# A change to a kernel

A Trainium2 kernel in raw Bass. Each change is traced through the code before it is run; then its result is given, and at the end why.

## The inputs

The reference program's inputs, by name, type and shape:

~~~text
x: float32 [2048, 64]
adj: int32 [2048, 2048]
L0_gnn_Qw: float32 [64, 512]
L0_gnn_Qb: float32 [512]
L0_gnn_Kw: float32 [64, 512]
L0_gnn_Kb: float32 [512]
L0_gnn_Vw: float32 [64, 512]
L0_gnn_Vb: float32 [512]
L0_gnn_a: float32 [8, 1024, 8]
L0_gnn_Pw: float32 [512, 64]
L0_gnn_Pb: float32 [64]
L1_gnn_w_k: float32 [64, 8]
L1_gnn_w_q: float32 [64, 8]
L2_gnn_W: float32 [64, 64]
L2_gnn_a: float32 [128, 1]
~~~

## The kernel

This version passes the check below. Parts that the changes do not touch are left out, as marked.

~~~python
import math
from contextlib import ExitStack
import concourse.bass as bass
from concourse import mybir
P = 128
ALU = mybir.AluOpType
ACT = mybir.ActivationFunctionType
AX = mybir.AxisListType
F32 = mybir.dt.float32
BF16 = mybir.dt.bfloat16
U8 = mybir.dt.uint8
I32 = mybir.dt.int32
LN_EPS = 1e-5
NORM_EPS = 1e-12
BALL_EPS = 1e-7
# ... lines 16 to 19 left out
def gnn_stack(nc, x_d, adj_d, Qw, Qb, Kw, Kb, Vw, Vb, a_rel, Pw, Pb, w_k, w_q, W2, a2, out_d):
    N, D = x_d.shape
    NT = N // P
# ... lines 23 to 27 left out
    HALF = 512
    TW = 2 * HALF
    NB = N // TW
    PARTS = 3
    DA = D + 1
    DX = D + 2
    RING = 16
    BLOCKS = N // HALF
# ... lines 36 to 39 left out
    BLKS = 4
    NINE = PARTS * PARTS
    STAGED = 16
    TB = HALF // P
# ... lines 44 to 48 left out
    with ctx:
# ... lines 50 to 56 left out
        work = sb("work", [P, NT, D])
        ident = sb("ident", [P, P])
# ... lines 59 to 61 left out
        stat = sb("stat", [P, 8, NT])
        small = sb("small", [P, 64])
# ... lines 64 to 73 left out
        at = [0]
        def part(n, shape=None):
            v = big[:, at[0]:at[0] + n]
            at[0] += n
            return v
# ... lines 79 to 100 left out
        at[0] = 0
        wload = part(3 * DM).rearrange("p (w n) -> p w n", w=3)[0:DA, :, :]
        wv = outT[0:DA, 2, 2 * HALF:2 * HALF + DM]
        slot_l, slot_r = [outT[:, 2, 2 * HALF + DM + n * NT * SW // 2:2 * HALF + DM + (n + 1) * NT * SW // 2].bitcast(BF16)
                          .rearrange("p (t r) -> p t r", r=SW) for n in range(2)]
        wide_l, wide_r = [outT[:, 1, n * N // 2:(n + 1) * N // 2].bitcast(BF16).rearrange("p (t g r) -> p t g r", t=NT, r=SW)
                          for n in range(2)]
        wT = part(3 * DC * DA).rearrange("p (w c n) -> p w c n", w=3, c=DC)
        pw = part(DC * D).rearrange("p (c n) -> p c n", c=DC)
        assert at[0] <= H // 2 * N
# ... lines 111 to 114 left out
        at[0] = H // 2 * N
        w2ring = part(W2R * N).rearrange("p (r n) -> p r n", r=W2R)
        assert at[0] <= NT * N
        adj_r = ring.rearrange("p r n -> p (r n)").bitcast(BF16).rearrange("p (r n) -> p r n", n=N)
        ADJ_HOME = [adj_r[:, r, :] for r in range(FIRST)] + [outT[:, 3, r * N // 2:(r + 1) * N // 2].bitcast(BF16) for r in range(2)] + \
            [vrow[:, 1, r * N // 2:(r + 1) * N // 2].bitcast(BF16) for r in range(2)] + \
            [work[:, :, :].rearrange("p t d -> p (t d)").bitcast(BF16),
             h[:, :, :].rearrange("p t d -> p (t d)")[:, 0:N // 2].bitcast(BF16)]
# ... lines 123 to 129 left out
        spare = [vrow[:, n // 2, n % 2 * TW:(n % 2 + 1) * TW] for n in range(4)]
        sq1, sq2, yr = [spare[n].rearrange("p (t d) -> p t d", t=NT) for n in range(3)]
        cent = arel[0:D, :, :, :].rearrange("p r c h -> p (r c h)")
        GROUPS = slice(0, NT - TB), slice(NT - TB, NT)
        y_mean, y_prod = small[:, 24:24 + NT], small[:, 8:8 + NT]
# ... lines 135 to 139 left out
        wflat = work[:, :, :].rearrange("p t d -> p (t d)")
        yflat = y[:, :, :].rearrange("p t d -> p (t d)")
        hT2 = hT[:, 0:N // 2]
# ... lines 143 to 146 left out
        k_slot = hT[:, N // 2:N // 2 + NT * E2 // 4].bitcast(BF16).rearrange("p (t e) -> p t e", t=NT // 2)
        yT = hT
        v2 = y[:, :, :]
        den_t = y[:, :, :].rearrange("p t d -> p (t d)").rearrange("p (b n) -> p b n", b=2)
        Y = [y[:, :, :], h[:, :, 0:D], y[:, :, :], h[:, :, 0:D]]
        APPS = len(Y)
        at[0] = 0
        lhs3 = part(N)
        rden = part(N)
        rdis = part(N)
        NW = 8
        wA = part(NW * HALF).rearrange("p (r n) -> p r n", r=NW)
        wB = part(NW * HALF).rearrange("p (r n) -> p r n", r=NW)
        wC = part(NW * HALF).rearrange("p (r n) -> p r n", r=NW)
        wD = part(NW * HALF).rearrange("p (r n) -> p r n", r=NW)
# ... lines 162 to 169 stand in the diff
        split_d = nc.dram_tensor("split_scratch", [NQ, PARTS, N], BF16, kind="Internal").ap()
        m_d = nc.dram_tensor("max_scratch", [H, N], F32, kind="Internal").ap()
        den_d = nc.dram_tensor("den_scratch", [H * BLOCKS, 4, HALF], F32, kind="Internal").ap()
        rden_d = nc.dram_tensor("rden_scratch", [H * BLOCKS, HALF], F32, kind="Internal").ap()
        names = """x_in w_in a_in l12_in staged0 staged1 vrow_in0 vrow_in1 vrow2 rows_out out_done ids ids2
            ones dve_chain adj_turned adj_copied ln_var ln_std h_ready h_turned hT_ready
            w_turned w_copied wa_done wall_ready s_done mx_done mx_read mxrow mxb tab_in tab_ready split_ready
            split_turned split_copied m_turned m_copied m_out vw_done vw_ready vp_done vp_read vals_done vals_read slots_built slots_turned slots_in v_scaled
# ... lines 178 to 186 stand in the diff
        staged = [s["staged0"], s["staged1"]]
        vrow_in = [s["vrow_in0"], s["vrow_in1"]]
        rrow_in = [s["rrow_in0"], s["rrow_in1"]]
        def bc(v, n=D):
            return v.unsqueeze(2).to_broadcast([P, NT, n])
        TILES0 = H * PER_HEAD
        BY_ROW = H * BLOCKS - 2
        UNITS = TILES0 // 4 * 3
# ... lines 195 to 212 left out
        def _(sp):
            sp.dma_start(x[:, :, :], x_d.rearrange("(t p) d -> p t d", p=P)).then_inc(s["x_in"], 16)
            for n, (w, b) in enumerate(((Qw, Qb), (Kw, Kb), (Vw, Vb))):
                sp.dma_start(wload[0:D, n, :], w).then_inc(s["w_in"], 16)
                sp.dma_start(wload[D:DA, n, :], b.rearrange("(o n) -> o n", o=1)).then_inc(s["w_in"], 16)
# ... lines 218 to 231 left out
            def stage_row(head):
                sp.dma_start(vrow[:, head % 2, :], m_d[head:head + 1, :].to_broadcast([P, N])).then_inc(vrow_in[head % 2], 16)
            def stage_rows(head, q):
                b, g, w = head % 2, q // 2, q % 2
                r0 = 32 * g + NINE * w
                sp.dma_start(op_l[r0:r0 + NINE, b, :],
                             split_d[(2 + w) * H + head, :, :].unsqueeze(1).to_broadcast([PARTS, PARTS, N]))\
                    .then_inc(staged[b], 16)
                sp.dma_start(op_r[r0:r0 + NINE, b, :],
                             split_d[w * H + head, :, :].unsqueeze(0).to_broadcast([PARTS, PARTS, N]))\
                    .then_inc(staged[b], 16)
            def stage_slot(n, c):
                head, q = (n + BLOCKS + 1) // BLOCKS, (n + 1) % BLOCKS * 3 + c
                if 2 <= head < H:
                    if q == 0:
                        stage_row(head)
                    elif q < 9:
# ... lines 249 to 275 left out
            sp.wait_ge(s["out_done"], 16)
        PROLOGUE = [("w", 0), ("fold", 0), ("hT", 0), ("vw", 0), ("s", 0), ("adj", 0), ("adj", 1), ("max", 0), ("adj", 2),
                    ("max", 1), ("value", 0), ("adj", 3), ("value", 1), ("adj", 4), ("tab", 0), ("value", 2), ("adj", 5),
                    ("value", 3), ("adj", 6), ("adj", 7), ("split", 0), ("slots", 0)]
        TILES1 = [(2 * jp + w, b) for jp in range(NT // 2) for b in range(NB) for w in range(2)]
        n1 = len(TILES1)
        def diagonal(jt):
            return (jt, jt // TB, jt % TB, TB)
# ... lines 284 to 295 stand in the diff
            for jt, c, b0, b1 in TILES3[k]:
                yield at * P, jt, c, b0 * P, (b1 - b0) * P
                at += b1 - b0
        def mirrors(k):
            for at, jt, c, i0, width in pieces(k):
                skip = P if c == jt // TB else 0
                if width > skip:
                    yield at + skip, jt, c * TB + (i0 + skip) // P, (width - skip) // P
        FINAL = {}
        for k in range(n3):
            for n, (at, jt, c, i0, width) in enumerate(pieces(k)):
                FINAL[c] = (k, 0, n)
            for n, (at, jt, ib, blocks) in enumerate(mirrors(k)):
                FINAL[jt // TB] = (k, 1, n)
        LAG_T, LAG_M, LAG_S = 4, 5, 6
# ... lines 311 to 313 left out
        def _(pool):
            pool.memset(ident[:, :], 0.0).then_inc(s["ids"], 1)
            pool.memset(identb[:, :], 0.0).then_inc(s["ids"], 1)
            pool.wait_ge(s["ids"], 2)
            for m in (ident, identb):
# ... lines 319 to 337 left out
            def normalise(n):
# ... lines 339 to 341 left out
                dst = accT[:, i0:i0 + HALF] if n < BLOCKS else blk[:, n % BLKS, :]
                pool.tensor_tensor(dst, blk[:, n % BLKS, :], rrow[:, n % 2, :], ALU.mult).then_inc(s["normed"], 1)
# ... lines 344 to 364 left out
            pool.tensor_tensor(h[:, :, 0:D], yr, bc(y_mean), ALU.subtract).then_inc(s["h_copied"], 1)
# ... lines 366 to 368 left out
            pool.tensor_tensor(h[:, :, 0:D], h[:, :, 0:D], bc(stat[:, 2, :]), ALU.mult).then_inc(s["h_copied"], 1)
# ... lines 370 to 374 left out
                                     k_part[:, c, w, :, :, 0:E]).then_inc(s["k_slots"], 1)
            pool.tensor_tensor(x[:, :, :], work[:, :, :], bc(stat[:, 7, :]), ALU.add).then_inc(s["x_back"], 1)
            for k in range(n3 + 1):
                if k < n3:
                    u = k % NW
                    pool.wait_ge(s["logs"], 2 * k + 2)
                    pool.tensor_tensor(wB[:, u, :], wB[:, u, :], wA[:, u, :], ALU.subtract).then_inc(s["ratio"], 1)
                if k >= 1:
# ... lines 383 to 395 stand in the diff
            def link(ins):
                chain[0] += 1
                ins.then_inc(s["dve_chain"], 1)
                dve.wait_ge(s["dve_chain"], chain[0])
            def ts(out, in_, s1, s2, o0, o1=None):
                if o1 is None:
                    return dve.tensor_scalar(out, in_, s1, None, o0)
                return dve.tensor_scalar(out, in_, s1, s2, o0, o1)
            def tt(out, a, b, op):
                return dve.tensor_tensor(out, a, b, op)
            roots = [0]
            def root(dst, var, of=slice(0, NT)):
                ts(stat[:, 4, of], var, 1.0, None, ALU.mult).then_inc(s["ln_var"], 1)
                roots[0] += 1
                dve.wait_ge(s["ln_std"], roots[0])
                link(dve.reciprocal(stat[:, 6, of], stat[:, 5, of]))
                link(tt(stat[:, 6, of], stat[:, 6, of], var, ALU.mult))
                link(tt(stat[:, 6, of], stat[:, 6, of], stat[:, 5, of], ALU.add))
                link(ts(stat[:, 6, of], stat[:, 6, of], 0.5, None, ALU.mult))
                link(dve.reciprocal(dst, stat[:, 6, of]))
            def center(v):
                link(dve.reduce_sum(stat[:, 0, :], v, AX.X))
                link(dve.scalar_tensor_tensor(work[:, :, :], bc(stat[:, 0, :]), -1.0 / D, v, ALU.mult, ALU.add))
            def sum_squares(dst, v, scratch):
                link(tt(scratch, v, v, ALU.mult))
                link(dve.reduce_sum(dst, scratch, AX.X))
            def layer_norm_of(of, signal):
                n = of.stop - of.start
                link(dve.reduce_sum(stat[:, 0, of], x[:, of, :], AX.X))
                link(dve.scalar_tensor_tensor(work[:, of, :], stat[:, 0, of].unsqueeze(2).to_broadcast([P, n, D]), -1.0 / D,
                                              x[:, of, :], ALU.mult, ALU.add))
                link(tt(h[:, of, 0:D], work[:, of, :], work[:, of, :], ALU.mult))
                link(dve.reduce_sum(stat[:, 1, of], h[:, of, 0:D], AX.X))
                link(ts(stat[:, 1, of], stat[:, 1, of], 1.0 / D, LN_EPS, ALU.mult, ALU.add))
                root(stat[:, 2, of], stat[:, 1, of], of)
                dve.scalar_tensor_tensor(h[:, of, 0:D], work[:, of, :], 0.0,
                                         stat[:, 2, of].unsqueeze(2).to_broadcast([P, n, D]), ALU.max, ALU.mult)\
                    .then_inc(s[signal], 1)
            def layer_norm(signal=None):
                center(x[:, :, :])
                sum_squares(stat[:, 1, :], work[:, :, :], h[:, :, 0:D])
                link(ts(stat[:, 1, :], stat[:, 1, :], 1.0 / D, LN_EPS, ALU.mult, ALU.add))
                root(stat[:, 2, :], stat[:, 1, :])
                r = dve.scalar_tensor_tensor(h[:, :, 0:D], work[:, :, :], 0.0, bc(stat[:, 2, :]), ALU.max, ALU.mult)
# ... lines 440 to 443 left out
            def split3(src, rem, dst):
                link(dve.tensor_copy(dst[:, :, 0, :], src))
                link(tt(rem, src, dst[:, :, 0, :], ALU.subtract))
                link(dve.tensor_copy(dst[:, :, 1, :], rem))
                link(tt(rem, rem, dst[:, :, 1, :], ALU.subtract))
                dve.tensor_copy(dst[:, :, 2, :], rem).then_inc(s["split_ready"], 1)
            def copy_h(n, rows):
                dve.wait_ge(s["h_turned"], n)
                dve.tensor_copy(hT[0:rows, 0:N // 2], ps[0:rows, 0:2, :].rearrange("p b n -> p (b n)"))\
                    .then_inc(s["hT_ready"], 1)
            dve.memset(h[:, :, D:DA], 1.0)
            dve.wait_ge(s["x_in"], 16)
            layer_norm("h_ready")
            copy_h(1, DA)
            dve.wait_ge(s["wa_done"], 1)
            dve.tensor_copy(wall[:, :], ps[0:DA, 7, 0:NQ]).then_inc(s["wall_ready"], 1)
            dve.wait_ge(s["vw_done"], 1)
            for w in range(2):
                r = dve.tensor_copy(wv.rearrange("p (c w d) -> p w c d", w=2, d=D)[:, w, :, :],
                                    ps[0:DA, 5 + w, 0:DC * D].rearrange("p (c d) -> p c d", d=D))
# ... lines 464 to 467 left out
            dve.reduce_max(small[:, 0:RH], s_nat[:, RH:2 * RH, :], AX.X).then_inc(s["mx_done"], 1)
            dve.wait_ge(s["mx_read"], 1)
            link(dve.reduce_max(small[0:RH, 20:21], ps[0:RH, 7, 0:P], AX.X))
            ts(small[0:RH, 24:24 + RH], ident[0:RH, 0:RH], small[0:RH, 20:21], None, ALU.mult).then_inc(s["mxrow"], 1)
# ... lines 472 to 485 left out
            ts(etab[:, 3 * RH:3 * RH + H, :], m_nat[:, 0:H, :], ROW_CAP, None, ALU.min).then_inc(s["tab_in"], 1)
# ... lines 487 to 500 left out
            for dst, src in ((wide_l, slot_l), (wide_r, slot_r)):
                dve.tensor_copy(dst, src.unsqueeze(2).to_broadcast([P, NT, P // SW, SW])).then_inc(s["slots_built"], 1)
# ... lines 503 to 515 left out
            def reciprocal_row(n):
# ... lines 517 to 519 left out
                dve.reciprocal(rden0[:, b, :], rden0[:, 2 + b, :]).then_inc(s["rden_ready"], 1)
# ... lines 521 to 533 left out
            dve.reduce_sum(fold2[:, DA:DX], ident[:, 0:P:32], AX.X).then_inc(s["fold_ready"], 1)
# ... lines 535 to 559 left out
            def add_rows(n):
# ... lines 561 to 571 left out
                ts(yr[:, of, :], work[:, of, :], 0.0, None, ALU.max).then_inc(s["relu_ready"], 1)
# ... lines 573 to 586 left out
            ts(y_mean, stat[:, 0, :], 1.0 / D, None, ALU.mult).then_inc(s["means"], 1)
# ... lines 588 to 598 left out
            dve.tensor_copy(w2c[:, D:DX], ps[0:D, 5, 5 * D:5 * D + 2]).then_inc(s["wall_ready"], 1)
# ... lines 600 to 616 left out
            dve.reduce_max(small[:, 0:2], stat[:, 0:2, :].rearrange("p a t -> p (a t)").rearrange("p (t w) -> p w t", w=2),
                           AX.X).then_inc(s["mx_done"], 1)
            dve.wait_ge(s["big_ready"], 1)
            link(dve.reduce_max(small[0:1, 2:4], ps[0:1, 6, 0:2 * P].rearrange("p (w n) -> p w n", w=2), AX.X))
            tt(small[0:1, 4:5], small[0:1, 2:3], small[0:1, 3:4], ALU.mult).then_inc(s["big_b"], 1)
# ... lines 622 to 624 left out
            dve.tensor_copy(kT[0:E2, 0:TW], psb[0:E2, 2, :]).then_inc(s["kq_ready"], 1)
            dve.wait_ge(s["big_s"], 1)
            ts(small[:, 6:7], ps[:, 6, 2 * P:2 * P + 1], -1.0, None, ALU.mult).then_inc(s["big_bias"], 1)
            for k in range(n1):
# ... lines 629 to 631 left out
                tt(e, e, mask[:, jt, b * TW:(b + 1) * TW], ALU.mult).then_inc(s["e_masked"], 1)
# ... lines 633 to 655 left out
            for c in range(BLOCKS):
                of = slice(c * TB, (c + 1) * TB)
                take_y(APPS - 1, c)
                dve.wait_ge(s["y_ready"], (APPS - 1) * BLOCKS + c + 1)
# ... lines 660 to 664 left out
            dve.reduce_max(small[:, 0:1], s2v[:, 1, :], AX.X).then_inc(s["mx_done"], 1)
            dve.wait_ge(s["mx_read"], 2)
            dve.reduce_max(small[0:1, 20:21], ps[0:1, 4, 3 * P:4 * P], AX.X).then_inc(s["mxrow"], 1)
# ... lines 668 to 671 left out
            ts(tab2[:, 2, :], s2v[:, 1, :], SLOPE, None, ALU.mult).then_inc(s["tab_in"], 1)
            dve.wait_ge(s["tab_ready"], 2)
            tt(v2.rearrange("p (b t) d -> p b t d", b=BLOCKS), wh[:, :, :, 0:D],
               tab2[:, 2, :].rearrange("p (b t) -> p b t", b=BLOCKS).unsqueeze(3).to_broadcast([P, BLOCKS, TB, D]), ALU.mult)\
                .then_inc(s["wh_ready"], 1)
            def join_halves(c):
                dve.wait_ge(s["half2_out"], c + 1)
                dve.tensor_tensor(out2T[0:D, c * HALF:(c + 1) * HALF], ps[0:D, c, :], half2[0:D, c, :], ALU.add)\
                    .then_inc(s["acc2_out"], 1)
            for b in range(NB):
                dve.wait_ge(s["vrow2"], 2 * b + 2)
                for jt in range(NT):
                    if jt >= W2R:
                        dve.wait_ge(s["denned2"], b * NT // 2 + (jt - W2R) // 4 * 2 + 2)
# ... lines 686 to 688 left out
                    dve.scalar_tensor_tensor(w2ring[:, jt % W2R, b * TW:(b + 1) * TW], vrow2[:, b * TW:(b + 1) * TW],
                                             tab2[:, 1, jt:jt + 1], mask[:, jt, b * TW:(b + 1) * TW], ALU.max, ALU.mult)\
                        .then_inc(s["gated"], 1)
            join_halves(2)
            join_halves(3)
            dve.wait_ge(s["den2_turned"], 2)
            link(dve.reduce_sum(stat[:, 2, :], ps[:, 4:8, :].rearrange("p b (t w r) -> p (b t) w r", w=4, r=32)[:, :, :, 0], AX.X))
            link(dve.reciprocal(stat[:, 3, :], stat[:, 2, :]))
            dve.wait_ge(s["out_turned"], 2)
            link(tt(y[:, :, :], ps[:, 0:2, :].rearrange("p b (t d) -> p (b t) d", d=D), bc(stat[:, 3, :]), ALU.mult))
            ts(work[:, :, :], y[:, :, :], 0.0, None, ALU.min).then_inc(s["x2"], 1)
            link(dve.scalar_tensor_tensor(x[:, :, :], y[:, :, :], 0.0, x[:, :, :], ALU.max, ALU.add))
            dve.wait_ge(s["x2"], 2)
            link(dve.scalar_tensor_tensor(x[:, :, :], work[:, :, :], 1.0, x[:, :, :], ALU.subtract, ALU.add))
            layer_norm("h3_ready")
            dve.wait_ge(s["h3_ready"], 1)
            link(tt(work[:, :, :], h[:, :, 0:D], h[:, :, 0:D], ALU.mult))
            link(dve.reduce_sum(h[:, :, DA:DX].rearrange("p t o -> p (t o)"), work[:, :, :], AX.X))
            for v in range(2):
                dve.memset(g3[:, v, :, D + v:D + v + 1], 1.0)
                r = dve.tensor_copy(g3[:, v, :, D + 1 - v:D + 2 - v], h[:, :, DA:DX])
            r.then_inc(s["h_ready"], 1)
            for dst, bank, sem, n in ((lhs3, 0, s["h_turned"], 4), (rden, 4, s["g_turned"], 1), (rdis, 0, s["g_turned"], 2)):
                dve.wait_ge(sem, n)
                dve.tensor_copy(dst[0:DX, 0:TW], ps[0:DX, bank:bank + 2, :].rearrange("p b n -> p (b n)"))\
                    .then_inc(s["g_read"], 1)
            top2 = (1.0 - 1e-5) ** 2
            for k in range(n3 + LAG_M):
                if k >= LAG_M:
# ... lines 718 to 720 left out
                    for at, jt, ib, blocks in mirrors(m):
                        r = tt(wA[:, u, at:at + blocks * P].rearrange("p (j n) -> p j n", n=P),
                               ps[:, 2, at:at + blocks * P].rearrange("p (j n) -> p j n", n=P),
                               mask[:, ib:ib + blocks, jt * P:(jt + 1) * P], ALU.mult)
                    r.then_inc(s["mirrored"], 1)
                if k < n3:
                    u = k % NW
                    if k >= NW:
                        dve.wait_ge(s["sums"], k - NW + 1)
                    dve.wait_ge(s["den"], k + 1)
                    ts(wD[:, u, :], ps[:, 0, :], BALL_EPS, top2, ALU.max, ALU.mult).then_inc(s["den_c"], 1)
                if 2 <= k < n3 + 2:
                    u = (k - 2) % NW
                    dve.wait_ge(s["un"], k - 1)
                    dve.scalar_tensor_tensor(wB[:, u, :], wB[:, u, :], -0.5, wA[:, u, :], ALU.mult, ALU.subtract)\
                        .then_inc(s["scl"], 1)
                if k < n3:
# ... lines 738 to 740 left out
                    dve.scalar_tensor_tensor(wB[:, u, :], ps[:, 1, :], BALL_EPS, wD[:, u, :], ALU.max, ALU.min)\
                        .then_inc(s["dis_c"], 1)
                if 3 <= k < n3 + 3:
                    m = k - 3
                    u = m % NW
                    dve.wait_ge(s["scl_e"], m + 1)
                    dve.wait_ge(s["art"], m + 1)
                    tt(wD[:, u, :], ps[:, 3, :], wD[:, u, :], ALU.mult).then_inc(s["wgt"], 1)
                    dve.wait_ge(s["wgt"], m + 1)
                    for at, jt, c, i0, width in pieces(m):
# ... lines 751 to 803 stand in the diff
        @block.scalar
        def _(act):
            def root(n, of=slice(0, NT)):
                act.wait_ge(s["ln_var"], n)
                act.activation(stat[:, 5, of], stat[:, 4, of], ACT.Sqrt).then_inc(s["ln_std"], 1)
            def copy_h(n, rows):
                act.wait_ge(s["h_turned"], n)
                act.activation(hT[0:rows, N // 2:N], ps[0:rows, 2:4, :].rearrange("p b n -> p (b n)"), ACT.Copy)\
                    .then_inc(s["hT_ready"], 1)
            def adj_out(n, bank):
                t, w = n // 2, n % 2
                act.wait_ge(s["adj_turned"], n + 1)
                act.activation(mask[:, w * HB:(w + 1) * HB, t * P:(t + 1) * P],
                               psb[:, bank, :].rearrange("p (j n) -> p j n", n=P), ACT.Copy).then_inc(s["adj_copied"], 1)
            def first_values_out(i):
                act.wait_ge(s["vp_done"], i + 1)
                act.activation(vp[:, 0:EARLY, i * TB:(i + 1) * TB, :].rearrange("p h t d -> p t h d"),
                               ps[:, 5 + i % 2, :].rearrange("p (t h d) -> p t h d", t=TB, d=D), ACT.Copy)\
                    .then_inc(s["vp_read"], 1)
            def values_out(t):
                act.wait_ge(s["vals_done"], t + 1)
                act.activation(vp[:, EARLY:H, t, :], ps[:, slot("value", t), 0:(H - EARLY) * D].rearrange("p (h d) -> p h d", d=D),
                               ACT.Copy).then_inc(s["vals_read"], 1)
            for kind, t in PROLOGUE:
                if kind == "w":
                    act.wait_ge(s["w_turned"], 1)
                    for n in range(3):
                        act.activation(wT[:, n, :, :], ps[:, 4 + n, 0:DC * P].rearrange("p (c n) -> p c n", c=DC)[:, :, 0:DA],
                                       ACT.Copy).then_inc(s["w_copied"], 1)
                    root(1)
                    act.preload_act_table_set("natural_log_exp_and_others")
                elif kind == "adj":
                    adj_out(t, t % 4)
                elif kind == "value":
                    first_values_out(t)
                elif kind == "hT":
                    copy_h(1, DA)
                elif kind == "tab":
# ... lines 842 to 844 left out
                    act.activation(mT[:, :], ps[:, 7, 0:P], ACT.Copy).then_inc(s["m_copied"], 1)
                elif kind == "slots":
                    for b in range(2):
                        act.wait_ge(s["slots_turned"], b + 3)
                        act.activation(op_r[:, 0, b * 2 * HALF:(b + 1) * 2 * HALF], psb[:, 2 + b, :], ACT.Copy)\
                            .then_inc(s["slots_in"], 1)
                    act.wait_ge(s["split_turned"], 1)
                    act.activation(splitT[:, 2 * HALF:], psb[:, 7, HALF:], ACT.Copy).then_inc(s["split_copied"], 1)
            def main_out(n):
# ... lines 854 to 860 left out
                act.activation(blk[:, n % BLKS, :], ps[:, MAIN, :], ACT.Copy).then_inc(s["main_free"], 1)
            def den_out(n):
# ... lines 863 to 865 left out
                act.activation(den_t[:, n % 2, :], ps[:, DEN, :], ACT.Copy).then_inc(s["den_free"], 1)
            def square(dst, src, n):
                act.wait_ge(s["relu_ready"], n + 1)
                act.activation(dst[:, GROUPS[n], :], src[:, GROUPS[n], :], ACT.Square).then_inc(s["squared"], 1)
            def turned_out(bank, cols, n):
                act.wait_ge(s["h_turned"], n + 2)
                o = bank * HALF - n * HALF // 2 + cols.start
                act.activation(hT2[:, o:o + cols.stop - cols.start], ps[:, bank, cols], ACT.Copy)\
                    .then_inc(s["hT_ready"], 1)
            for v in range(LAST):
                for kind, k in trio(v):
                    at_slot = slot(kind, k)
                    if kind == "tile":
                        act.wait_ge(s["crossed"], k + 1)
                        act.activation(ps[:, at_slot, :], ps[:, at_slot, :], ACT.Relu, scale=-1.0).then_inc(s["relus"], 1)
# ... lines 881 to 900 left out
            act.activation(small[0:1, 5:6], small[0:1, 4:5], ACT.Sqrt, scale=1.0 / E).then_inc(s["big_b"], 1)
            act.preload_act_table_set("natural_log_exp_and_others")
            act.wait_ge(s["big_bias"], 1)
            for k in range(n1):
                (jt, b), p2 = TILES1[k], k % 2
                act.wait_ge(s["e_scores"], k + 1)
                act.activation(eT[:, jt, b * TW:(b + 1) * TW], ps[:, 2 * p2:2 * p2 + 2, :].rearrange("p b n -> p (b n)"),
                               ACT.Exp, bias=small[:, 6:7], scale=1.0 / math.sqrt(E)).then_inc(s["e_exp"], 1)
            def y_out(n, c):
# ... lines 910 to 913 left out
                act.activation(yT[:, c * HALF:(c + 1) * HALF], ps[:, 4 + c, :], ACT.Copy).then_inc(s["y_read"], 1)
            def hT_out(c):
                act.wait_ge(s["hc_turned"], c + 1)
                act.activation(hT[0:DA, c * HALF:(c + 1) * HALF], ps[0:DA, c, :], ACT.Copy).then_inc(s["hTc_ready"], 1)
            for n in range(APPS - 1):
                for c in range(BLOCKS):
                    y_out(n, c)
            for c in range(BLOCKS):
                y_out(APPS - 1, c)
                if c >= 2:
                    hT_out(c - 2)
                root(3 + c, slice(c * TB, (c + 1) * TB))
# ... lines 926 to 930 left out
            for c in range(BLOCKS):
                act.wait_ge(s["row_bc"], c + 1)
                act.activation(ps[:, c, :], ps[:, c, :], ACT.Relu, bias=small[:, 40:41]).then_inc(s["relus"], 1)
                act.wait_ge(s["relus"], TILES0 + c + 1)
                act.activation(vrow2[:, c * HALF:(c + 1) * HALF], ps[:, c, :], ACT.Exp, scale=SLOPE - 1.0)\
                    .then_inc(s["vrow2"], 1)
            for b in range(NB):
                for c in (2 * b, 2 * b + 1):
                    act.wait_ge(s["products2"], b * NT + NT - 2 + c % 2 + 1)
                    act.activation(half2[0:D, c, :], ps[D:2 * D, c, :], ACT.Copy).then_inc(s["half2_out"], 1)
                for c in (2 * b, 2 * b + 1):
                    act.wait_ge(s["denned2"], b * NT // 2 + NT // 2 - 2 + c % 2 + 1)
                    act.activation(hT[:, c * HALF:(c + 1) * HALF], ps[:, 4 + c, :], ACT.Copy).then_inc(s["den2_out"], 1)
            act.wait_ge(s["x2"], 1)
            act.activation(work[:, :, :], work[:, :, :], ACT.Exp).then_inc(s["x2"], 1)
            root(7)
            act.preload_act_table_set("natural_log_exp_and_others")
            act.wait_ge(s["h3_ready"], 1)
            for v in range(2):
                act.activation(g3[:, v, :, 0:D], h[:, :, 0:D], ACT.Copy, scale=-2.0).then_inc(s["h2_ready"], 1)
            for dst, bank, sem, n in ((lhs3, 2, s["h_turned"], 4), (rden, 6, s["g_turned"], 1), (rdis, 2, s["g_turned"], 2)):
                act.wait_ge(sem, n)
                act.activation(dst[0:DX, TW:N], ps[0:DX, bank:bank + 2, :].rearrange("p b n -> p (b n)"), ACT.Copy)\
                    .then_inc(s["g_read_b"], 1)
            for k in range(n3 + 2):
                if k < n3:
# ... lines 957 to 961 left out
                if 1 <= k <= n3:
                    u = (k - 1) % NW
                    act.wait_ge(s["ratio"], k)
                    act.activation(wC[:, u, :], wB[:, u, :], ACT.Exp, scale=0.5).then_inc(s["un"], 1)
                    act.wait_ge(s["un"], k)
                    act.activation(wD[:, u, :], wC[:, u, :], ACT.Ln, bias=1.0, scale=1.0 - 1e-5).then_inc(s["l1"], 1)
                    act.wait_ge(s["l1"], k)
                    act.activation(wC[:, u, :], wC[:, u, :], ACT.Ln, bias=1.0, scale=-(1.0 - 1e-5)).then_inc(s["l2"], 1)
                if k >= 2:
                    u = (k - 2) % NW
                    act.wait_ge(s["scl"], k - 1)
# ... lines 973 to 980 stand in the diff
        @block.tensor
        def _(pe):
            def turn(dst_bank, src, rows, sem, n=NT):
                for t in range(n):
                    r = pe.transpose(ps[0:rows, dst_bank + t // 4, t % 4 * P:(t % 4 + 1) * P], src(t), ident[:, :])
                r.then_inc(sem, 1)
            pe.wait_ge(s["ids2"], 2)
            RH = REL * H
            nblk = NQ * PARTS * NT // P
            def weights():
                pe.wait_ge(s["w_in"], 16 * 6)
                for n in range(3):
                    cols = wload[:, n, :].rearrange("k (p c) -> k c p", c=DC) if n < 2 else \
                        wload[:, n, :].rearrange("k (c p) -> k c p", c=DC)
                    for c in range(DC):
                        r = pe.transpose(ps[:, 4 + n, c * P:c * P + DA], cols[:, c, :], ident[0:DA, 0:DA])
# ... lines 997 to 1004 left out
            def features():
                pe.wait_ge(s["h_ready"], 1)
                turn(0, lambda t: h[:, t, 0:DA], DA, s["h_turned"])
            def fold():
                pe.wait_ge(s["w_copied"], 3)
                pe.wait_ge(s["a_in"], 16 * 3)
                for n in range(2):
                    for r in range(REL):
                        for c in range(DC):
                            o = (n * REL + r) * H
                            m = pe.matmul(ps[0:DA, 7, o:o + H], wT[:, n, c, :], arel[:, r, n * DC + c, :],
                                          start=(c == 0), stop=(c == DC - 1))
                m.then_inc(s["wa_done"], 1)
            def value_weights():
                for hh in range(H):
                    c, p0 = hh // 2, hh % 2 * D
                    m = pe.matmul(ps[0:DA, 5 + hh % 2, c * D:(c + 1) * D], wT[p0:p0 + D, 2, c, :], pw[p0:p0 + D, c, :],
                                  start=True, stop=True)
                m.then_inc(s["vw_done"], 1)
            def score_vectors():
                pe.wait_ge(s["hT_ready"], 2)
                pe.wait_ge(s["wall_ready"], 1)
                for t in range(NT):
                    m = pe.matmul(ps[:, 4, t * NQ:(t + 1) * NQ], hT[0:DA, t * P:(t + 1) * P], wall[:, :],
                                  start=True, stop=True)
                m.then_inc(s["s_done"], 1)
            def first_values(i):
# ... lines 1032 to 1034 left out
                for j in range(TB):
                    m = pe.matmul(ps[:, 5 + i % 2, j * EARLY * D:(j + 1) * EARLY * D], hT[0:DA, (i * TB + j) * P:(i * TB + j + 1) * P],
                                  wv[:, 0:EARLY * D], start=True, stop=True)
                m.then_inc(s["vp_done"], 1)
            def maxima(step):
                if step == 0:
                    pe.wait_ge(s["mx_done"], 1)
                    pe.transpose(ps[0:RH, 7, 0:P], small[:, 0:RH], ident[:, :]).then_inc(s["mx_read"], 1)
                elif step == 1:
                    pe.wait_ge(s["mxrow"], 1)
                    pe.wait_ge(s["ones"], 1)
                    pe.matmul(ps[:, 7, P:P + RH], onesf[0:RH, :], small[0:RH, 24:24 + RH], start=True, stop=True)\
# ... lines 1047 to 1135 left out
            def earlier_heads():
# ... lines 1137 to 1146 left out
                pe.transpose(ps[0:D, 4, 0:D], w2[:, :], ident[0:D, 0:D]).then_inc(s["w_turned"], 1)
# ... lines 1148 to 1219 left out
            pe.matmul(ps[:, 6, 2 * P:2 * P + 1], onesf[0:1, :], small[0:1, 5:6], start=True, stop=True).then_inc(s["big_s"], 1)
# ... lines 1221 to 1243 left out
            def turn_y(n, c):
                pe.wait_ge(s["y_read"], n * BLOCKS + c + 1)
# ... lines 1246 to 1250 left out
            def turn_h(c):
                pe.wait_ge(s["hc_ready"], c + 1)
                for t in range(c * TB, (c + 1) * TB):
                    r = pe.transpose(ps[0:DA, c, t % TB * P:(t % TB + 1) * P], h[:, t, 0:DA], ident[:, :])
                r.then_inc(s["hc_turned"], 1)
            def values2(c):
                pe.wait_ge(s["hTc_ready"], c + 1)
# ... lines 1258 to 1261 left out
            def row_scores(c):
                pe.wait_ge(s["hTc_ready"], c + 1)
                pe.matmul(ps[:, c, :], w2c[:, D:DA].to_broadcast([D, P]), hT[0:D, c * HALF:(c + 1) * HALF],
                          start=True, stop=True).then_inc(s["row_bc"], 1)
            pe.wait_ge(s["wall_ready"], 2)
            for n in range(1, APPS):
                for c in range(BLOCKS):
                    pe.wait_ge(s["y_read"], (n - 1) * BLOCKS + c + 1)
                    for jp in range(NT // 2):
# ... lines 1271 to 1274 left out
                        elif jp == 2:
                            turn_y(n, c - 1)
                        elif n == APPS - 1 and c >= 2 and jp == 6:
                            turn_h(c - 2)
                        elif n == APPS - 1 and c == 3 and jp == 4:
# ... lines 1280 to 1286 left out
            turn_y(APPS - 1, BLOCKS - 1)
# ... lines 1288 to 1295 left out
            pe.transpose(ps[0:1, 4, 3 * P:4 * P], small[:, 0:1], ident[:, :]).then_inc(s["mx_read"], 1)
            pe.wait_ge(s["mxrow"], 2)
            pe.matmul(ps[:, 4, 3 * P - 1:3 * P], onesf[0:1, :], small[0:1, 20:21], start=True, stop=True).then_inc(s["mxb"], 1)
            row_scores(2)
            row_scores(3)
            def turn_out(b):
                pe.wait_ge(s["den2_out"], 2 * b + 2)
                for t in range(b * HB, (b + 1) * HB):
                    r = pe.transpose(ps[:, 4 + t // 4, t % 4 * P:(t % 4 + 1) * P], hT[:, t * P:(t + 1) * P], ident[:, :])
                r.then_inc(s["den2_turned"], 1)
                pe.wait_ge(s["acc2_out"], 2 * b + 2)
                for t in range(b * HB, (b + 1) * HB):
                    r = pe.transpose(ps[:, t // 8, t % 8 * D:(t % 8 + 1) * D], out2T[0:D, t * P:(t + 1) * P], ident[0:D, 0:D])
                r.then_inc(s["out_turned"], 1)
            pe.wait_ge(s["wh_ready"], 1)
            for b in range(NB):
                for jp in range(NT // 2):
                    pe.wait_ge(s["gated"], b * NT + 2 * jp + 2)
                    for c in (2 * b, 2 * b + 1):
# ... lines 1315 to 1319 left out
                        m.then_inc(s["products2"], 1)
                    if jp % 2:
                        for c in (2 * b, 2 * b + 1):
# ... lines 1323 to 1327 left out
                            m.then_inc(s["denned2"], 1)
                    if b == 1 and jp == 4:
                        turn_out(0)
            turn_out(1)
            pe.wait_ge(s["h_ready"], 2)
            pe.wait_ge(s["h2_ready"], 2)
            turn(0, lambda t: h[:, t, :], DX, s["h_turned"])
            turn(4, lambda t: g3[:, 0, t, :], DX, s["g_turned"])
            pe.wait_ge(s["g_read"], 1)
            pe.wait_ge(s["g_read_b"], 1)
# ... lines 1338 to 1344 stand in the diff
                            pe.wait_ge(read, k)
                        for at, jt, c, i0, width in pieces(k):
                            r = pe.matmul(ps[:, bank, at:at + width], lhs3[0:DX, jt * P:(jt + 1) * P],
                                          rhs[0:DX, c * HALF + i0:c * HALF + i0 + width], start=True, stop=True)
                        r.then_inc(sem, 1)
                m = k - LAG_T
                if 0 <= m < n3:
                    pe.wait_ge(s["wgt"], m + 1)
                    if m >= 1:
                        pe.wait_ge(s["mirrored"], m)
                    for at, jt, ib, blocks in mirrors(m):
                        for o in range(at, at + blocks * P, P):
                            r = pe.transpose(ps[:, 2, o:o + P], wD[:, m % NW, o:o + P], ident[:, :])
                    r.then_inc(s["turned3"], 1)
                m = k - LAG_S
                if m >= 0:
                    u = m % NW
                    pe.wait_ge(s["wm3"], m + 1)
                    for n, (at, jt, c, i0, width) in enumerate(pieces(m)):
                        pe.matmul(ps[0:DX, 4 + c, i0:i0 + width], h[:, jt, :], wC[:, u, at:at + width], start=(jt == 0),
                                  stop=(FINAL[c] == (m, 0, n)))
                    pe.wait_ge(s["mirrored"], m + 1)
                    for n, (at, jt, ib, blocks) in enumerate(mirrors(m)):
                        for j in range(blocks):
                            r = pe.matmul(ps[0:DX, 4 + jt // TB, jt % TB * P:jt % TB * P + P], h[:, ib + j, :],
# ... lines 1370 to 1379 stand in the diff
    import numpy as _np
    import concourse.bacc as _bacc
    from concourse import mybir as _mybir
    from concourse.bass_utils import run_bass_kernel_spmd as _run
    nc = _bacc.Bacc("TRN2", target_bir_lowering=False, num_devices=1)
    arrays, args = {}, []
    for name in _INS:
        a = _np.ascontiguousarray(inputs[name])
        arrays[f"in_{name}_dram"] = a
        args.append(nc.dram_tensor(f"in_{name}_dram", a.shape, _mybir.dt.from_np(a.dtype), kind="ExternalInput").ap())
# ... lines 1390 to 1393 left out
~~~

## The check

Each version is built for the chip and then run in the instruction-level simulator with its race detector on. The run must end, and the outputs must be finite and agree with the reference within bounds. A version can fail by a data race, a semaphore race, a deadlock, NaN or inf, wrong values, a read of memory that it has not written, or a refusal by the build. The simulator fills memory that was never written with NaN and refuses most reads of bytes that still belong to an earlier tile. The race detector takes semaphore waits and drains, with what follows from them, as order. Queue order serves between TensorE's matmuls and transposes, except in the row-tile case below; on another engine it does not order a compute instruction's write after an earlier compute instruction's read, whatever the distance. It also counts as data races, when nothing orders them, two engines on one PSUM bank and 32-partition quadrant, reads included; two matmuls from different row tiles of one tiling mode into one bank and quadrant; and two Pool instructions in which different Q7 cores both read or both write the same 16 partitions, the cores being counted from each operand's start partition. A wait on an engine's compute instruction covers its earlier compute instructions. Most reads of SBUF or PSUM bytes last written under another tensor's name are refused, padding included.

## Change 1, to the kernel above

~~~diff
--- before.py
+++ after.py
@@ -162,8 +162,7 @@
         assert at[0] <= NT * N
         at[0] = 3 * N
         g3 = part(2 * NT * DX).rearrange("p (v t d) -> p v t d", v=2, t=NT)
-        at[0] = 3 * N
-        z = part(NT * DX).rearrange("p (t d) -> p t d", t=NT)
+        at[0] = NT * N - 2 * NT * D
         w3 = part(NT * D).rearrange("p (t d) -> p t d", t=NT)
         ps = ctx.enter_context(nc.psum_tensor("ps", [P, 8, HALF], F32))
         psb = ps[:, :, :].rearrange("p b n -> p (b n)").bitcast(BF16).rearrange("p (b n) -> p b n", b=8)
@@ -178,9 +177,9 @@
             based crossed relus floored selected products denned main_free den_free den_dma den_in rden_ready rden_dma rrow_in0 rrow_in1 normed added
             last_den last_rows acc_rows out_turned fold_ready x_ready q_slots k_slots kq_parts relu_ready squared means scaled x_back wkq_ready cent_done h_copied kq_ready kqn_done big_ready kq_t big_b big_s
             big_bias e_scores e_exp e_masked e_products y_read y_turned y_ready y_products wh_done
-            wh_ready s2_done hc_ready hc_turned hTc_ready row_bc gated products2 denned2 half2_out acc2_out den2_out den2_turned
+            wh_ready hc_ready hc_turned hTc_ready row_bc gated products2 denned2 half2_out acc2_out den2_out den2_turned
             x2 den dis den_c dis_c logs ratio un l1 l2 art scl scl_e wgt wm3 turned3
-            mirrored sums z_turned th_in th h3_ready h2_ready beta_ready s2_scaled v_ready h_dot coef_ready
+            mirrored sums z_turned th_in th h3_ready h2_ready beta_ready dotted z_scaled last_read y_ready3 y_squared coef_ready
             h_scaled g_turned g_read g_read_b""".split()
         s = {n: ctx.enter_context(nc.semaphore(n)) for n in names}
         adj_in = [ctx.enter_context(nc.semaphore(f"adj_in{n}")) for n in range(NHOME)]
@@ -284,12 +283,12 @@
         TILES3 = [[diagonal(0)]] + [[(0, c, 0, TB)] for c in range(1, BLOCKS)]
         for jt in range(1, NT):
             TILES3 += [[(jt, c, 0, TB)] for c in range(BLOCKS - 1, jt // TB, -1)]
+            if jt % (2 * TB) == TB:
+                TILES3.append([diagonal(jt - 2), diagonal(jt + 2)])
             if jt % TB == 0:
                 TILES3.append([diagonal(jt)])
             elif jt % TB == 3:
                 TILES3.append([diagonal(jt - 2), diagonal(jt)])
-            elif jt % (2 * TB) == TB + 2:
-                TILES3.append([diagonal(jt - TB), diagonal(jt)])
         n3 = len(TILES3)
         def pieces(k):
             at = 0
@@ -383,13 +382,8 @@
                     u = (k - 1) % NW
                     pool.wait_ge(s["l2"], k)
                     pool.tensor_tensor(wD[:, u, :], wD[:, u, :], wC[:, u, :], ALU.subtract).then_inc(s["art"], 1)
-            hf = h[:, :, 0:D]
-            pool.wait_ge(s["beta_ready"], 1)
-            pool.tensor_tensor(y[:, :, :], z[:, :, 0:D], bc(stat[:, 0, :]), ALU.mult).then_inc(s["s2_scaled"], 1)
-            pool.wait_ge(s["v_ready"], 1)
-            pool.tensor_tensor(work[:, :, :], hf, y[:, :, :], ALU.mult).then_inc(s["h_dot"], 1)
             pool.wait_ge(s["coef_ready"], 1)
-            pool.tensor_tensor(work[:, :, :], hf, bc(stat[:, 4, :]), ALU.mult).then_inc(s["h_scaled"], 1)
+            pool.tensor_tensor(work[:, :, :], h[:, :, 0:D], bc(stat[:, 4, :]), ALU.mult).then_inc(s["h_scaled"], 1)
         @block.vector
         def _(dve):
             chain = [0]
@@ -751,53 +745,66 @@
                         r = tt(wC[:, u, at:at + width], wD[:, u, at:at + width],
                                mask[:, jt, c * HALF + i0:c * HALF + i0 + width], ALU.mult)
                     r.then_inc(s["wm3"], 1)
-            dve.wait_ge(s["sums"], n3)
-            dve.tensor_copy(yT[0:DX, 0:TW], ps[0:DX, 4:6, :].rearrange("p b n -> p (b n)")).then_inc(s["y_read"], 1)
-            dve.wait_ge(s["z_turned"], 1)
-            link(dve.tensor_copy(z[:, :, :], ps[:, 0:4, :].rearrange("p b (t d) -> p (b t) d", d=P)[:, :, 0:DX]))
             hf, n2 = h[:, :, 0:D], h[:, :, DA:DX].rearrange("p t o -> p (t o)")
-            S2, S1, S3 = z[:, :, 0:D], z[:, :, D], z[:, :, DA]
-            def dot(dst, a, b):
-                link(tt(w3[:, :, :], a, b, ALU.mult))
-                link(dve.reduce_sum(dst, w3[:, :, :], AX.X))
-            beta, c2 = stat[:, 0, :], stat[:, 1, :]
-            yy = small[:, 40:40 + NT]
+            z4 = ps[:, 4:8, :].rearrange("p b (t d) -> p b t d", d=P)
+            def by_bank(v):
+                return v.rearrange("p (b t) d -> p b t d", t=TB)
+            def by_bank1(v):
+                return v.rearrange("p (b t) -> p b t", t=TB)
+            beta, c2, hS, a, t2 = stat[:, 0, :], stat[:, 1, :], stat[:, 2, :], stat[:, 3, :], stat[:, 5, :]
+            s13 = stat[:, 7, :]
+            yy, rc2, hy = small[:, 40:40 + NT], small[:, 24:24 + NT], small[:, 8:8 + NT]
+            half_ball = 0.5 * (1.0 - 1e-5)
             ts(beta, n2, -1.0, 1.0, ALU.mult, ALU.add).then_inc(s["beta_ready"], 1)
             dve.wait_ge(s["beta_ready"], 1)
             link(ts(c2, beta, BALL_EPS, None, ALU.max))
-            dot(stat[:, 2, :], hf, S2)
-            link(dve.scalar_tensor_tensor(stat[:, 2, :], stat[:, 2, :], -2.0, S1, ALU.mult, ALU.add))
-            link(tt(stat[:, 2, :], stat[:, 2, :], S3, ALU.add))
-            link(tt(work[:, :, :], hf, bc(stat[:, 2, :]), ALU.mult))
-            dve.wait_ge(s["s2_scaled"], 1)
-            link(tt(y[:, :, :], y[:, :, :], work[:, :, :], ALU.subtract))
-            ts(y[:, :, :], y[:, :, :], 0.5 * (1.0 - 1e-5), None, ALU.mult).then_inc(s["v_ready"], 1)
-            dve.wait_ge(s["v_ready"], 1)
-            dot(yy, y[:, :, :], y[:, :, :])
-            link(ts(stat[:, 3, :], yy, 1e-30, None, ALU.max))
-            root(stat[:, 7, :], stat[:, 3, :])
-            link(tt(stat[:, 6, :], stat[:, 6, :], c2, ALU.mult))
-            link(ts(stat[:, 6, :], stat[:, 6, :], BALL_EPS, None, ALU.max))
-            link(dve.reciprocal(stat[:, 7, :], stat[:, 6, :]))
-            link(tt(stat[:, 7, :], stat[:, 7, :], c2, ALU.mult))
-            dve.reciprocal(stat[:, 3, :], stat[:, 7, :]).then_inc(s["th_in"], 1)
-            dve.wait_ge(s["h_dot"], 1)
-            link(dve.reduce_sum(stat[:, 2, :], work[:, :, :], AX.X))
+            link(dve.reciprocal(rc2, c2))
+            def dots(b0, b1):
+                of = slice(b0 * TB, b1 * TB)
+                link(tt(by_bank(w3)[:, b0:b1, :, :], by_bank(hf)[:, b0:b1, :, :], z4[:, b0:b1, :, 0:D], ALU.mult))
+                dve.reduce_sum(by_bank1(s13)[:, b0:b1, :], z4[:, b0:b1, :, D:DX], AX.X).then_inc(s["dotted"], 1)
+                link(dve.reduce_sum(hS[:, of], w3[:, of, :], AX.X))
+            dve.wait_ge(s["z_turned"], BLOCKS - 1)
+            dots(0, BLOCKS - 1)
+            dve.wait_ge(s["sums"], n3)
+            dve.tensor_copy(yT[0:DX, N - HALF:N], ps[0:DX, 7, :]).then_inc(s["last_read"], 1)
+            dve.wait_ge(s["z_turned"], BLOCKS)
+            dots(BLOCKS - 1, BLOCKS)
+            dve.wait_ge(s["dotted"], 2)
+            link(dve.scalar_tensor_tensor(a, hS, -2.0, s13, ALU.mult, ALU.add))
+            link(tt(work[:, :, :], hf, bc(a), ALU.mult))
+            dve.wait_ge(s["z_scaled"], 1)
+            tt(y[:, :, :], y[:, :, :], work[:, :, :], ALU.subtract).then_inc(s["y_ready3"], 1)
+            tt(hy, beta, hS, ALU.mult)
+            link(tt(a, a, n2, ALU.mult))
+            link(tt(hy, hy, a, ALU.subtract))
+            dve.wait_ge(s["y_squared"], 1)
+            link(dve.reduce_sum(yy, w3[:, :, :], AX.X))
+            ts(stat[:, 4, :], yy, half_ball ** 2, 1e-30, ALU.mult, ALU.max).then_inc(s["ln_var"], 1)
+            roots[0] += 1
+            dve.wait_ge(s["ln_std"], roots[0])
+            link(dve.reciprocal(stat[:, 6, :], stat[:, 5, :]))
+            link(tt(stat[:, 6, :], stat[:, 6, :], stat[:, 4, :], ALU.mult))
+            link(tt(stat[:, 6, :], stat[:, 6, :], stat[:, 5, :], ALU.add))
+            link(dve.scalar_tensor_tensor(stat[:, 6, :], stat[:, 6, :], 0.5, c2, ALU.mult, ALU.mult))
+            dve.scalar_tensor_tensor(stat[:, 3, :], stat[:, 6, :], BALL_EPS, rc2, ALU.max, ALU.mult).then_inc(s["th_in"], 1)
+            dve.wait_ge(s["th_in"], 1)
+            link(dve.reciprocal(stat[:, 7, :], stat[:, 3, :]))
             dve.wait_ge(s["th"], 1)
-            link(tt(stat[:, 5, :], stat[:, 5, :], stat[:, 7, :], ALU.mult))
-            link(tt(stat[:, 2, :], stat[:, 2, :], stat[:, 5, :], ALU.mult))
-            link(tt(stat[:, 3, :], yy, stat[:, 5, :], ALU.mult))
-            link(tt(stat[:, 3, :], stat[:, 3, :], stat[:, 5, :], ALU.mult))
-            link(ts(stat[:, 2, :], stat[:, 2, :], 2.0, 1.0, ALU.mult, ALU.add))
-            link(tt(stat[:, 4, :], stat[:, 2, :], stat[:, 3, :], ALU.add))
-            link(tt(stat[:, 3, :], stat[:, 3, :], n2, ALU.mult))
-            link(tt(stat[:, 2, :], stat[:, 2, :], stat[:, 3, :], ALU.add))
-            link(ts(stat[:, 2, :], stat[:, 2, :], BALL_EPS, None, ALU.max))
-            link(dve.reciprocal(stat[:, 2, :], stat[:, 2, :]))
+            link(dve.scalar_tensor_tensor(t2, t2, half_ball, stat[:, 7, :], ALU.mult, ALU.mult))
+            tt(hy, hy, t2, ALU.mult)
+            link(tt(yy, yy, t2, ALU.mult))
+            tt(beta, beta, t2, ALU.mult)
+            ts(hy, hy, 2.0, 1.0, ALU.mult, ALU.add)
+            link(tt(yy, yy, t2, ALU.mult))
+            tt(stat[:, 4, :], hy, yy, ALU.add)
+            link(tt(yy, yy, n2, ALU.mult))
+            link(tt(hy, hy, yy, ALU.add))
+            link(ts(hy, hy, BALL_EPS, None, ALU.max))
+            link(dve.reciprocal(stat[:, 2, :], hy))
+            link(tt(beta, beta, stat[:, 2, :], ALU.mult))
             tt(stat[:, 4, :], stat[:, 4, :], stat[:, 2, :], ALU.mult).then_inc(s["coef_ready"], 1)
-            link(tt(stat[:, 2, :], beta, stat[:, 2, :], ALU.mult))
-            link(tt(stat[:, 2, :], stat[:, 2, :], stat[:, 5, :], ALU.mult))
-            link(tt(y[:, :, :], y[:, :, :], bc(stat[:, 2, :]), ALU.mult))
+            link(tt(y[:, :, :], y[:, :, :], bc(beta), ALU.mult))
             link(tt(x[:, :, :], x[:, :, :], y[:, :, :], ALU.add))
             dve.wait_ge(s["h_scaled"], 1)
             tt(x[:, :, :], x[:, :, :], work[:, :, :], ALU.add).then_inc(s["x_ready"], 4)
@@ -973,8 +980,17 @@
                     if k >= 3:
                         act.wait_ge(s["wgt"], k - 2)
                     act.activation(ps[:, 3, :], wB[:, u, :], ACT.Exp).then_inc(s["scl_e"], 1)
-            act.wait_ge(s["sums"], n3)
-            act.activation(yT[0:DX, TW:N], ps[0:DX, 6:8, :].rearrange("p b n -> p (b n)"), ACT.Copy).then_inc(s["y_read"], 1)
+            for c in range(BLOCKS - 1):
+                act.wait_ge(s["sums"], FINAL[c][0] + 1)
+                act.activation(yT[0:DX, c * HALF:(c + 1) * HALF], ps[0:DX, 4 + c, :], ACT.Copy).then_inc(s["y_read"], 1)
+            act.wait_ge(s["beta_ready"], 1)
+            for t in range(NT):
+                if t % HALF == 0 or t == NT - TB:
+                    act.wait_ge(s["dotted"], t * 2 // NT + 1)
+                r = act.activation(y[:, t, :], ps[:, 4 + t // TB, t % TB * P:t % TB * P + D], ACT.Copy, scale=stat[:, 0, t:t + 1])
+            r.then_inc(s["z_scaled"], 1)
+            act.wait_ge(s["y_ready3"], 1)
+            act.activation(w3[:, :, :], y[:, :, :], ACT.Square).then_inc(s["y_squared"], 1)
             root(8)
             act.wait_ge(s["th_in"], 1)
             act.activation(stat[:, 5, :], stat[:, 3, :], ACT.Tanh).then_inc(s["th"], 1)
@@ -1338,7 +1354,18 @@
             turn(0, lambda t: g3[:, 1, t, :], DX, s["g_turned"])
             pe.wait_ge(s["g_read"], 3)
             pe.wait_ge(s["g_read_b"], 3)
+            def turn_sums(c):
+                if c < BLOCKS - 1:
+                    pe.wait_ge(s["y_read"], APPS * BLOCKS + c + 1)
+                else:
+                    pe.wait_ge(s["last_read"], 1)
+                for t in range(c * TB, (c + 1) * TB):
+                    r = pe.transpose(ps[:, 4 + c, t % TB * P:t % TB * P + DX], yT[0:DX, t * P:(t + 1) * P], ident[0:DX, 0:DX])
+                r.then_inc(s["z_turned"], 1)
             for k in range(n3 + LAG_S):
+                if k == n3 + LAG_S - 1:
+                    for c in range(BLOCKS - 1):
+                        turn_sums(c)
                 if k < n3:
                     for bank, rhs, sem, read in ((0, rden, s["den"], s["den_c"]), (1, rdis, s["dis"], s["dis_c"])):
                         if k >= 1:
@@ -1370,10 +1397,7 @@
                                           wA[:, u, at + j * P:at + (j + 1) * P], start=False,
                                           stop=(FINAL[jt // TB] == (m, 1, n) and j == blocks - 1))
                     r.then_inc(s["sums"], 1)
-            pe.wait_ge(s["y_read"], APPS * BLOCKS + 2)
-            for t in range(NT):
-                r = pe.transpose(ps[:, t // 4, t % 4 * P:t % 4 * P + DX], yT[0:DX, t * P:(t + 1) * P], ident[0:DX, 0:DX])
-            r.then_inc(s["z_turned"], 1)
+            turn_sums(BLOCKS - 1)
 _INS = ['x', 'adj', 'L0_gnn_Qw', 'L0_gnn_Qb', 'L0_gnn_Kw', 'L0_gnn_Kb', 'L0_gnn_Vw', 'L0_gnn_Vb', 'L0_gnn_a',
         'L0_gnn_Pw', 'L0_gnn_Pb', 'L1_gnn_w_k', 'L1_gnn_w_q', 'L2_gnn_W', 'L2_gnn_a']
 def kernel(**inputs):
~~~

### Trace

1. The diff, hunk by hunk.
- Hunk 1: `z` removed; `w3` moves to `big` offset `NT*N - 2*NT*D`.
- Hunk 2: semaphores `s2_done`, `s2_scaled`, `v_ready`, `h_dot` dropped; `dotted`, `z_scaled`, `last_read`, `y_ready3`, `y_squared` added.
- Hunk 3: order of the diagonal pairs in `TILES3`; this touches `FINAL` and the `start=(jt == 0)` groups in banks 4..7.
- Hunk 4: Pool loses its `beta_ready` and `v_ready` waits and two multiplies.
- Hunk 5: the DVE tail reads banks 4..7 as `z4`; new `s13 = stat[:,7]`, `rc2`, `hy`, `a`, `t2`; some `link`s dropped.
- Hunk 6: ACT copies banks 4..6 to `yT`, scales banks 4..7 into `y`, squares `y` into `w3`.
- Hunks 7, 8: PE `turn_sums(c)` transposes `yT` into bank `4+c`; c=0..2 at the last loop trip, c=3 after the loop.

2. Constants. `copy_h` moves `ps[0:rows, 0:2, :]` into `hT[.., 0:N//2]`, so N/2 = 1024 and N = 2048. NT=16, BLOCKS=4, TB=4, NB=2, HALF=512. Eight tiles of D per bank in `turn_out` give D=64, DX=66.

3. `w3`. Offset 32768 − 2048 = 30720, length 1024 fp32. `wD` ends at 3·2048 + 4·8·512 = 22528, and `g3` spans 6144..8256. No overlap with the rings. `dots` writes `w3` before any read, all under `big`. The declaration of `big` is left out; `assert at[0] <= NT * N` bounds it at 32768 and 31744 fits.

4. `TILES3`. Diagonals: 0 at the start; jt=3 gives (1,3); jt=4 gives (2,6) then 4; jt=7 gives (5,7); 8; jt=11 gives (9,11); jt=12 gives (10,14) then 12; jt=15 gives (13,15). All 16 appear once. Widths: 1+3, 2+6, 10+14 take 3+1, 2+2, 2+2 blocks, 512 columns each. Count: 4 for jt=0, then off-diagonals 9+8+4 = 21, diagonals 6 pairs + 3 singles = 9; n3 = 34. The tail is k=30 (9,11), 31 (10,14), 32 (12), 33 (13,15). `FINAL[2][0]` = 31, `FINAL[3][0]` = 33. `start=True` occurs only on k=0..3, ahead of all accumulation in those banks.

5. Is there a deadlock around `turn_sums`? At PE k=39, `sums` stands at 33 (m=32 ran at k=38). ACT's copy for c=2 needs `sums >= 32`: met. ACT's loop ends at k=35 with `scl >= 34`, `wgt >= 33`. `scl` 34 comes from DVE k=35 and needs only `un` 34; `wgt` 33 also comes at DVE k=35. Neither needs PE k=39. `y_read` is at 16 after four applications, so ACT brings 17, 18, 19, matching `APPS*BLOCKS + c + 1`. PE m=33 needs `mirrored >= 34`, from DVE k=38, before DVE waits on `z_turned`. No cycle here.

6. Banks 4..6 before the scaling loop. PE matmuls → `sums` → ACT copy → `y_read` → PE transpose → `z_turned` 3 → DVE `dots(0,3)`. Meanwhile m=33 writes only bank 7 (`4 + 13//4`, `4 + 15//4`). Bank 7: `sums >= 34` → DVE copy → `last_read` → transpose → `z_turned` 4 → `dots(3,4)`. Both chains are closed by waits.

7. The ACT scaling loop. The guard is `if t % HALF == 0 or t == NT - TB`, and the wait is `dotted >= t*2//NT + 1`.
- t=0: 0 % 512 = 0, wait `dotted >= 1`.
- t=1..11: `t % 512` is nonzero, no wait. Banks 4..6 are covered by `dotted` 1, whose `reduce_sum` is the last DVE read of those banks.
- t=12: `t == 12`, wait `12*2//16 + 1 = 24//16 + 1 = 2`. This is `dotted >= 2`.
- t=13..15: bank 7, under the same wait.
Does ACT reach bank 7 before its transposes? `dotted` 2 comes from `dots(3,4)`, after `dve.wait_ge(s["z_turned"], BLOCKS)`. So the odd-looking guard yields the right value. DVE does not touch PSUM after that `reduce_sum`. ACT on banks 4..6 runs beside DVE on bank 7, different banks. `beta_ready` orders the `scale=stat[:,0,t:t+1]` read. DVE's earlier use of `y` precedes `dotted`.

8. Cross-engine `y`, `w3`, `work`. `z_scaled` → DVE subtract → `y_ready3` → ACT Square writes `w3`; the DVE reads of `w3` were linked earlier. `y_squared` → `reduce_sum(yy, w3)`. DVE's later `beta` write follows `z_scaled`. Pool's write of `work` waits `coef_ready`, after the DVE subtract that reads `work`, and `h_scaled` gates the last read. The removed Pool waits guarded only removed instructions.

9. DVE neighbours, first group. In `dots`, the unlinked `reduce_sum` writes `stat[:,7]`, and the linked one after covers it. `tt(hy, beta, hS)` is unlinked, followed by `link(tt(a, a, n2))`, which covers it before `hy` is read. The earlier read of `a` through `bc(a)` was linked. `stat[:,3]` is written with `th_in` and waited; `a` was last read under a link. `stat[:,7]` is rewritten long after `s13` was read under a link. `roots` reaches 8, matching ACT `root(8)`; ACT's Tanh write to `stat[:,5]` follows `th_in`, after DVE's linked reads.

10. DVE neighbours after `th`.
- `tt(hy, hy, t2)` unlinked, then `link(tt(yy, yy, t2))`: covered.
- `tt(beta, beta, t2)` and `ts(hy, hy, 2.0, 1.0, ...)` unlinked, then `link(tt(yy, yy, t2))`: none shares a written operand with another, and the link covers all three.
- `tt(stat[:, 4, :], hy, yy, ALU.add)` has no `link` and no `then_inc`. It reads `yy = small[:, 40:56]`.
- The next instruction is `link(tt(yy, yy, n2, ALU.mult))`, which writes `small[:, 40:56]`.
Is anything between the read and the write? The last wait is the link of the preceding `tt(yy, yy, t2)`, which completes before both. The link of the writer is waited after it issues, so it orders only later instructions. The check states that queue order off TensorE does not order a write after an earlier read. In the old code the matching line was `link(tt(stat[:, 4, :], stat[:, 2, :], stat[:, 3, :], ALU.add))`, linked before `stat[:,3]` was overwritten; the change drops that link. This pair is an unordered read then write of `yy`, on every schedule.

11. Remaining places. `link(tt(hy, hy, yy))` follows a link and is ordered. `coef_ready`'s instruction reads `stat[:,2]`, `stat[:,4]`, both under links. Operand legality: each DVE op in `dots` has at most one PSUM input; ACT writes SBUF; transposes write fp32 [128, 66] inside one bank, and only columns 0..65 per block are read. No printed line uses `s2_done`. Algebra: `hy = beta·hS − a·n2` equals h·y with unscaled y, and `half_ball` is folded into `t2` and the norm consistently.

12. Weighing. Steps 3 to 9 and 11 close; no deadlock, space or bank fault precedes the tail. The one fault shown is step 10: `tt(stat[:, 4, :], hy, yy, ALU.add)` reads `yy` with no wait before `tt(yy, yy, n2)` overwrites it on VectorE. It is independent of timing, so the race detector is expected to report a data race there.

Verdict before the run: it fails with a data race (chance of passing: 6 in 100).

### Result

The version passed the check. It also gave the right result on a Trainium2 chip.

## Why change 1 passed

A near version failed with a data race:

~~~text
PsumBankConflict: PSUM bank conflict (core 0): DVE READ(ps) and the earlier Activation READ(ps) both use PSUM bank 7, partitions 0-31, and nothing orders them: the earlier instruction is Activation instruction #935 and engine DVE is only synchronized with Activation instructions through #934.
Prior Instruction I-6310 : ACT Activation wait:S[sums]>=34 out=[dt.float32@hT_set+1536:[[2048, 66], [1, 256]]] in=[dt.float32@ps_set+3584:[[4096, 66], [1, 256]], 0, 1, 0] func=ActivationFunctionType.Copy  update:S[y_read]++1
[cut]
~~~

From that version to this one:

~~~diff
--- before.py
+++ after.py
@@ -768,5 +768,5 @@
             dots(0, BLOCKS - 1)
             dve.wait_ge(s["sums"], n3)
-            dve.tensor_copy(yT[0:DX, N - HALF // 2:N], ps[0:DX, 7, HALF // 2:HALF]).then_inc(s["last_read"], 1)
+            dve.tensor_copy(yT[0:DX, N - HALF:N], ps[0:DX, 7, :]).then_inc(s["last_read"], 1)
             dve.wait_ge(s["z_turned"], BLOCKS)
             dots(BLOCKS - 1, BLOCKS)
@@ -981,9 +981,7 @@
                         act.wait_ge(s["wgt"], k - 2)
                     act.activation(ps[:, 3, :], wB[:, u, :], ACT.Exp).then_inc(s["scl_e"], 1)
-            for c in range(BLOCKS):
-                end = N if c < BLOCKS - 1 else N - HALF // 2
-                end = min((c + 1) * HALF, end)
+            for c in range(BLOCKS - 1):
                 act.wait_ge(s["sums"], FINAL[c][0] + 1)
-                act.activation(yT[0:DX, c * HALF:end], ps[0:DX, 4 + c, 0:end - c * HALF], ACT.Copy).then_inc(s["y_read"], 1)
+                act.activation(yT[0:DX, c * HALF:(c + 1) * HALF], ps[0:DX, 4 + c, :], ACT.Copy).then_inc(s["y_read"], 1)
             act.wait_ge(s["beta_ready"], 1)
             for t in range(NT):
@@ -1358,6 +1356,7 @@
             pe.wait_ge(s["g_read_b"], 3)
             def turn_sums(c):
-                pe.wait_ge(s["y_read"], APPS * BLOCKS + c + 1)
-                if c == BLOCKS - 1:
+                if c < BLOCKS - 1:
+                    pe.wait_ge(s["y_read"], APPS * BLOCKS + c + 1)
+                else:
                     pe.wait_ge(s["last_read"], 1)
                 for t in range(c * TB, (c + 1) * TB):
~~~

The tightest place is PSUM bank 7. `sums` reaches n3 = 34 only with the last tile, and exactly one engine then reads the bank. ACT's copy loop is `for c in range(BLOCKS - 1)`, banks 4..6. DVE takes the whole of bank 7 with `dve.tensor_copy(yT[0:DX, N - HALF:N], ps[0:DX, 7, :])`. PE returns to it after `last_read`, DVE after `z_turned` 4. In this tail ACT first touches it at t = 12, after `dotted` reaches 2.

The near version split that copy. I-6310 is ACT's share: it waits for `sums` 34, reads `ps` at 3584 = 7·512, 256 columns wide, and writes `hT` at 1536. The DVE instruction is cut from the message; it is likely the copy of `ps[0:DX, 7, HALF // 2:HALF]`. For bank 7 both waited on `sums` alone; the DVE wait for `z_turned` 3 covers only ACT's copies of banks 4..6, so neither was ordered after the other. The rule is in the message and in the Trainium skill, "PSUM — Partial Sum Buffer": two engines on one bank and quadrant collide, even two readers on disjoint columns. The near version on a chip: not run.

The unlinked read of `yy` before its overwrite stands in this version and was not reported. No message says why. The right chip result is the only chip evidence.

The trace in hindsight. Step 12 went wrong: on step 10's "This pair is an unordered read then write of `yy`, on every schedule" it based its expected report and its 6 in 100. The code was read correctly: no wait lies between `tt(stat[:, 4, :], hy, yy, ALU.add)` and `link(tt(yy, yy, n2, ALU.mult))`. The assumption left unchecked was that the race detector reports this form of the stated write-after-read rule.

The old side of the diff, which passes, held a counterexample, its first line kept and its second removed. `tt(stat[:, 4, :], stat[:, 4, :], stat[:, 2, :], ALU.mult).then_inc(s["coef_ready"], 1)` was followed directly by `link(tt(stat[:, 2, :], beta, stat[:, 2, :], ALU.mult))`, with no wait between them. In both pairs the writer updates in place and reads the same bytes, which is likely why neither is reported (not run in isolation). The rule as worded and the result disagree here, and that precedent should have lowered the confidence sharply. The counts in steps 2 to 7 hold; the message's `sums` 34 is `FINAL[3][0] + 1`, which agrees with step 4, and steps 6 and 7 closed the bank 7 risk correctly.

To carry over. When a change drops waits in a same-engine VectorE chain, search the passing code, removed lines included, for the same read followed by an in-place overwrite before calling it a certain race. When a PSUM evacuation is shared between ScalarE and VectorE, check that the split gives each engine its own bank or quadrant, since a split by columns still collides when nothing orders the two.
